# A change to a kernel

A Trainium2 kernel in Tile for eight cores. Each change is traced through the code before it is run; then its result is given, and at the end why.

## The inputs

From the reference program:

~~~python
kernel_name = 'mk_xattn_ffn_d1_seqx_r2_eda8ad'
~~~

The reference program's inputs, by name, type and shape, before any split over the cores:

~~~text
x: bfloat16 [2, 2048, 512]
ctx_1024: bfloat16 [2, 77, 512]
L0_xattn_Wq: bfloat16 [512, 512]
L0_xattn_Wk: bfloat16 [512, 512]
L0_xattn_Wv: bfloat16 [512, 512]
L0_xattn_Wp: bfloat16 [512, 512]
L0_xattn_bp: bfloat16 [512]
L0_xattn_lq1: bfloat16 [16]
L0_xattn_lk1: bfloat16 [16]
L0_xattn_lq2: bfloat16 [16]
L0_xattn_lk2: bfloat16 [16]
L0_xattn_subln_w: bfloat16 [32]
L0_ffn_gate_w: bfloat16 [8, 512]
L0_ffn_w_gate: bfloat16 [8, 2048, 512]
L0_ffn_w_up: bfloat16 [8, 2048, 512]
L0_ffn_w_down: bfloat16 [8, 512, 2048]
~~~

## The kernel

This version passes the check below. Parts that the changes do not touch are left out, as marked.

~~~python
import contextlib
import math
import concourse.bass as bass
from concourse import mybir
from concourse.kernels.custom_comms.mesh import (
    tile_mesh_allgather_device,
    tile_mesh_alltoall_device,
)
F32 = mybir.dt.float32
BF = mybir.dt.bfloat16
I32 = mybir.dt.int32
I16 = mybir.dt.int16
ALU = mybir.AluOpType
ACTF = mybir.ActivationFunctionType
AX = mybir.AxisListType
PE, DVE, ACTE, POOL = (getattr(mybir.EngineType, n) for n in ("PE", "DVE", "Activation", "Pool"))
GROUPS = [list(range(8))]
LAM_INIT = 0.8 - 0.6 * math.exp(-0.3 * 4)
EPS = 1e-5
C8 = ("core_a", "core_b", "hbm")
def input_shard_spec():
    return {
        "x": (None, C8, None),
        "L0_ffn_w_gate": (C8, None, None),
        "L0_ffn_w_up": (C8, None, None),
        "L0_ffn_w_down": (C8, None, None),
    }
def kernel(tc, ins, outs):
    nc = tc.nc
    out = outs[0]
    with (
        tc.sbuf_pool(name="const", bufs=1) as cp,
        tc.sbuf_pool(name="work", bufs=2) as wp,
        tc.sbuf_pool(name="one", bufs=1) as op,
        tc.psum_pool(name="psum", bufs=3) as pp,
    ):
        Kernel(tc, nc, ins, out, cp, wp, op, pp).run()
class Side:
    def __init__(self, *gens):
        self.gens = list(gens)
    def step(self, n=1):
        while n > 0 and self.gens:
            try:
                next(self.gens[0])
                n -= 1
            except StopIteration:
                self.gens.pop(0)
    def drain(self):
        self.step(1 << 30)
def drive(main, side, rate):
    acc = 0.0
    for own in main:
        acc += rate if own is None else own
        n = int(acc)
        acc -= n
        side.step(n)
class Kernel:
    def __init__(self, tc, nc, ins, out, cp, wp, op, pp):
        self.tc, self.nc, self.ins, self.out = tc, nc, ins, out
        self.cp, self.wp, self.op, self.pp = cp, wp, op, pp
    def big(self, dt=F32, n=1024, name="big"):
        return self.pp.tile([128, n], dt, tag="big", bufs=2, name=name)
    def sm(self, dt=F32, name="sm"):
        return self.pp.tile([128, 512], dt, tag="sm", bufs=1, name=name)
    def py(self, dt=F32, name="py"):
        return self.pp.tile([128, 512], dt, tag="py", bufs=1, name=name)
    def rt(self, n=512, dt=F32, name="rt"):
        return self.pp.tile([128, n], dt, tag="rt", bufs=2, name=name)
    def run(self):
        self.idx, self.gt, self.xint, self.xnt, self.pt, self.rows, self.xn, self.rcv, self.ev = ({} for _ in range(9))
        self.x2 = [[None, None], [None, None]]
        self.xn2 = [None, None]
        self.afft = [None, None]
        self.turn = False
        self.nc.scalar.preload_act_table_set("natural_log_exp_and_others")
        self.load()
        prep = self.prep()
        with self.tc.manual_schedule(engines={PE, DVE, ACTE, POOL}):
            self.start(prep)
        o = self.att_o(0)
        self.emit(self.exp0, prep, self.att_qt_g(1))
        for _ in range(3):
            next(o)
        self.emit(self.att_q(1))
        for _ in range(3):
            next(o)
        m = self.att_s(1)
        with self.tc.issue_after(self.scaled):
            for _ in range(2):
                next(m)
        self.emit(o)
        self.exchange(0)
        with self.tc.issue_after(self.mid):
            for _ in range(2):
                next(m)
        with self.tc.issue_after(self.split):
            self.emit(m)
        r = self.route(0)
        next(r)
        with self.tc.issue_after(self.cast):
            self.emit(self.values(1))
        self.emit(r, self.att_m_g(1), self.att_exp(1))
        o, f = self.att_o(1), self.ffn(0)
        next(o)
        next(o)
        self.gather_dma(0)
        with self.tc.issue_after(self.fetch):
            self.clear()
        self.warm(6, after=self.last, into=self.py())
        self.gather(0)
        next(f)
        next(f)
        self.emit(o, self.exchange_g(1), self.route(1))
        self.gather_dma(1)
        for _ in range(18):
            next(f)
        with self.tc.issue_after(self.down):
            self.gather(1)
        self.emit(f, self.combine(0, 0), self.combine(0, 1), self.ffn(1))
    def emit(self, *gens):
        for g in gens:
            for _ in g:
                pass
    def start(self, prep):
        self.spare = self.rt
        self.consts()
        self.warm(10)
        self.emit(self.att_ln(0))
        self.nc.scalar.activation(out=self.gc[:], in_=self.gw[:], func=ACTF.Copy, accum_out=self.gs[:])
        self.selector(1)
        self.ctx_t()
        self.warm(3)
        self.att_qt(0)
        self.front()
        next(prep)
        next(prep)
        self.emit(self.keys_g(1))
        self.att_m(0)
        self.exp0 = self.att_exp(0)
        next(self.exp0)
        next(self.exp0)
        self.emit(self.att_ln(1), self.values(0))
        self.emit(self.consts_route())
    def att_m_g(self, b):
        self.att_m(b)
        yield
    def front(self):
        q, m, k0, k1 = self.att_q(0), self.att_s(0), self.keys_g(0, (0,)), self.keys_g(0, (1,))
        next(k0)
        next(q)
        self.emit(k0)
        next(q)
        next(m)
        self.emit(k1)
        for _ in range(4):
            next(q)
            next(m)
        next(m)
    def selector(self, b):
        (self.nc.vector if b == 0 else self.nc.gpsimd).tensor_scalar(
            out=self.kaug[b][96:128, :, :, :].rearrange("p c h k -> p (c h) k")[:, 0:32, :],
            in0=self.ident[96:128, 96:128].unsqueeze(2).broadcast_to([32, 32, 77]),
            scalar1=-1.0, scalar2=None, op0=ALU.mult)
    def ln1_alt(self, b):
        nc, wp, x = self.nc, self.wp, self.xs[b]
        xn = self.xn[b] = wp.tile([128, 2, 512], BF, name="xn")
        sm = wp.tile([128, 2, 2], F32, name="lasm", bufs=1)
        for j in range(2):
            nc.scalar.activation(out=xn[:, j, :], in_=x[:, j, :], func=ACTF.Copy, accum_out=sm[:, 0, j:j + 1])
            yield
        for j in range(2):
            nc.scalar.activation(out=xn[:, j, :], in_=x[:, j, :], func=ACTF.Square, accum_out=sm[:, 1, j:j + 1])
            yield
        nc.gpsimd.tensor_scalar(out=sm[:], in0=sm[:], scalar1=1.0 / 512, scalar2=None, op0=ALU.mult)
        m2 = wp.tile([128, 2], F32, name="lam2", bufs=1)
        nc.gpsimd.tensor_tensor(out=m2[:], in0=sm[:, 0, :], in1=sm[:, 0, :], op=ALU.mult)
        nc.gpsimd.tensor_tensor(out=m2[:], in0=sm[:, 1, :], in1=m2[:], op=ALU.subtract)
        nc.gpsimd.tensor_scalar(out=m2[:], in0=m2[:], scalar1=0.0, scalar2=None, op0=ALU.max)
        yield
        yield
        rs = wp.tile([128, 2], F32, name="lnrs")
        nc.scalar.activation(out=rs[:], in_=m2[:], func=ACTF.Ln, bias=self.epst[:, 0:1])
        nc.scalar.activation(out=rs[:], in_=rs[:], func=ACTF.Exp, scale=-0.5)
        nb = wp.tile([128, 2], F32, name="lanb", bufs=1)
        nc.gpsimd.tensor_tensor(out=nb[:], in0=sm[:, 0, :], in1=rs[:], op=ALU.mult)
        nc.gpsimd.tensor_scalar(out=nb[:], in0=nb[:], scalar1=-1.0, scalar2=None, op0=ALU.mult)
        yield
        yield
        for j in range(2):
            nc.scalar.activation(out=xn[:, j, :], in_=x[:, j, :], func=ACTF.Identity, scale=rs[:, j:j + 1], bias=nb[:, j:j + 1])
            yield
    def warm(self, n, into=None, after=None):
        nc = self.nc
        ps = self.rt() if into is None else into
        for i in range(n):
            if i == 0 and after is not None:
                nc.tensor.matmul(ps[:, 0:after.shape[-1]], lhsT=self.zero[:, 0:128], rhs=after, start=True, stop=True)
            else:
                nc.tensor.matmul(ps[:], lhsT=self.zero[:, 0:128], rhs=self.zero[:], start=True, stop=True)
    def load(self):
        nc, cp, ins = self.nc, self.cp, self.ins
        self.xs = [cp.tile([128, 2, 512], BF, name=f"x{b}") for b in range(2)]
        self.ctx = cp.tile([77, 2, 512], BF, name="ctx")
        wall = self.op.tile([128, 4, 4, 512], BF, name="wall", tag="b16", bufs=3)
        self.wt = {n: wall[:, i, :, :] for i, n in enumerate(["Wq", "Wk", "Wv", "Wp"])}
        def ldx(b):
            nc.sync.dma_start(out=self.xs[b][:], in_=ins["x"][b, :, :].rearrange("(p j) d -> p j d", j=2))
        def ldw(n):
            nc.sync.dma_start_transpose(out=self.wt[n], in_=ins["L0_xattn_" + n][:, :])
        nc.scalar.dma_start(out=self.ctx[:], in_=ins["ctx_1024"].rearrange("b k d -> k b d"))
        self.gw = cp.tile([8, 512], BF, name="gw")
        self.gs = cp.tile([8, 1], F32, name="gs")
        self.gc = self.op.tile([8, 512], F32, name="gc", tag="abc")
        nc.scalar.dma_start(out=self.gw[:], in_=ins["L0_ffn_gate_w"][:, :])
        ldx(0)
        ldw("Wk")
        ldw("Wq")
        ldx(1)
        ldw("Wv")
        self.bp = cp.tile([1, 512], BF, name="bp")
        nc.sync.dma_start(out=self.bp[:], in_=ins["L0_xattn_bp"][:].unsqueeze(0))
        self.lv = cp.tile([1, 4, 16], BF, name="lv")
        for i, n in enumerate(["lq1", "lk1", "lq2", "lk2"]):
            nc.sync.dma_start(out=self.lv[:, i, :], in_=ins["L0_xattn_" + n][:].unsqueeze(0))
        self.sub = cp.tile([1, 32], BF, name="sub")
        nc.sync.dma_start(out=self.sub[:], in_=ins["L0_xattn_subln_w"][:].unsqueeze(0))
        ldw("Wp")
        self.wg = cp.tile([128, 4, 2048], BF, name="wg")
        self.wu = cp.tile([128, 4, 2048], BF, name="wu")
        self.wd = cp.tile([128, 16, 512], BF, name="wd")
        nc.sync.dma_start_transpose(out=self.wg[:], in_=ins["L0_ffn_w_gate"][0, :, :])
        nc.sync.dma_start_transpose(out=self.wu[:], in_=ins["L0_ffn_w_up"][0, :, :])
        nc.sync.dma_start_transpose(out=self.wd[:], in_=ins["L0_ffn_w_down"][0, :, :])
        self.agd = [nc.dram_tensor(f"agd{b}", [1024, 1024], BF) for b in range(2)]
        self.dense = [[nc.dram_tensor(f"dense{b}{h}", [2048, 256], BF) for h in range(2)] for b in range(2)]
        self.zero = cp.tile([128, 512], BF, name="zero")
    def consts(self):
        nc, cp = self.nc, self.cp
        nc.vector.memset(self.zero[:], 0.0)
        self.epst = cp.tile([128, 1], F32, name="epst")
        nc.vector.memset(self.epst[:], EPS)
        idf = cp.tile([128, 128], BF, name="idf")
        nc.gpsimd.memset(idf[:], 0.0)
        nc.gpsimd.affine_select(out=idf[:], in_=idf[:], compare_op=ALU.not_equal, fill=1.0,
                                base=0, pattern=[[-1, 128]], channel_multiplier=1)
        self.ident = idf
        self.maskk = cp.tile([96, 6], BF, name="maskk")
        nc.gpsimd.memset(self.maskk[:], 1.0)
        nc.gpsimd.affine_select(out=self.maskk[:], in_=self.maskk[:], compare_op=ALU.is_ge, fill=0.0,
                                base=0, pattern=[[-16, 6]], channel_multiplier=1)
        nc.gpsimd.affine_select(out=self.maskk[:], in_=self.maskk[:], compare_op=ALU.is_ge, fill=0.0,
                                base=15, pattern=[[16, 6]], channel_multiplier=-1)
        self.onesf = cp.tile([1, 128], F32, name="onesf")
        nc.gpsimd.memset(self.onesf[:], 1.0)
        self.vaug = {}
        for b in range(2):
            self.vaug[b] = cp.tile([77, 16, 33], BF, name=f"vaug{b}")
            nc.gpsimd.memset(self.vaug[b][:, :, 32:33], 1.0)
        self.ones = cp.tile([128, 128], BF, name="ones")
        nc.gpsimd.memset(self.ones[:], 1.0)
        self.kaug, self.qaug = [], []
        for b in range(2):
            q = [cp.tile([128, 3, 256], BF, name=f"qaug{b}{h}") for h in range(2)]
            nc.gpsimd.memset(q[1][0:96, 2, :], 0.0)
            self.qaug.append(q)
            k = cp.tile([128, 6, 6, 77], BF, name=f"kaug{b}")
            nc.gpsimd.memset(k[0:96, 5, 0:2, :], 0.0)
            self.kaug.append(k)
        self.selector(0)
    def consts_route(self):
        nc, cp = self.nc, self.cp
        gc = self.gc
        self.ghl = self.op.tile([8, 2, 512], BF, name="ghl", tag="junk")
        nc.gpsimd.tensor_scalar(out=self.gs[:], in0=self.gs[:], scalar1=-1.0 / 512, scalar2=None, op0=ALU.mult)
        nc.gpsimd.tensor_scalar(out=gc[:], in0=self.gw[:], scalar1=self.gs[:, 0:1], scalar2=None, op0=ALU.add)
        nc.gpsimd.tensor_copy(out=self.ghl[:, 0, :], in_=gc[:])
        nc.gpsimd.tensor_tensor(out=self.ghl[:, 1, :], in0=gc[:], in1=self.ghl[:, 0, :], op=ALU.subtract)
        self.ones1 = cp.tile([128, 128], BF, name="ones1")
        nc.gpsimd.memset(self.ones1[:], 1.0)
        nc.gpsimd.memset(self.ones1[0:1, :], 0.0)
        self.tri = cp.tile([128, 128], BF, name="tri")
# ... lines 282 to 284 left out
        self.iotap = cp.tile([128, 1], F32, name="iotap")
        nc.gpsimd.iota(self.iotap[:], pattern=[[0, 1]], base=0, channel_multiplier=1,
                       allow_small_or_imprecise_dtypes=True)
        self.iota1 = cp.tile([128, 128], BF, name="iota1")
        nc.gpsimd.iota(self.iota1[:], pattern=[[1, 128]], base=1, channel_multiplier=0,
                       allow_small_or_imprecise_dtypes=True)
        self.k128 = cp.tile([128, 5], F32, name="k128")
        nc.gpsimd.iota(self.k128[:], pattern=[[128, 5]], base=0, channel_multiplier=0,
                       allow_small_or_imprecise_dtypes=True)
        self.mult = cp.tile([128, 3], F32, name="mult")
# ... lines 295 to 297 left out
        for b in range(2):
            v = cp.tile([128, 16, 5], BF, name=f"v5{b}")
# ... lines 300 to 305 left out
    def prep(self):
        nc, cp = self.nc, self.cp
        lp = cp.tile([1, 2, 16], F32, name="lp")
        for i in range(2):
            nc.gpsimd.tensor_tensor(out=lp[:, i, :], in0=self.lv[:, 2 * i, :], in1=self.lv[:, 2 * i + 1, :], op=ALU.mult)
        ls = cp.tile([1, 2], F32, name="ls")
# ... lines 312 to 314 left out
        subr = cp.tile([1, 4, 32], F32, name="subr")
# ... lines 316 to 318 left out
        nl = cp.tile([1, 1], F32, name="nl")
# ... lines 320 to 326 left out
        ns = cp.tile([128, 2], F32, name="ns")
# ... lines 328 to 331 left out
    def gate_t(self):
        nc = self.nc
        pg = self.big(dt=BF, n=512)
        for d in range(4):
            for i in range(2):
                o = (d * 2 + i) * 8
                nc.tensor.transpose(pg[:, o:o + 8], self.ghl[:, i, d * 128:(d + 1) * 128], self.ident[0:8, 0:8])
        self.gwt = self.cp.tile([128, 8, 8], BF, name="gwt")
        nc.vector.tensor_copy(out=self.gwt[:].rearrange("p a b -> p (a b)"), in_=pg[:, 0:64])
    def ctx_t(self):
        nc, cp = self.nc, self.cp
        ctxt = self.ctxt = cp.tile([128, 4, 2, 77], BF, name="ctxt")
        for b in range(2):
            ps = self.ab(0, BF)
            for d in range(4):
                nc.tensor.transpose(ps[:, d * 80:d * 80 + 77], self.ctx[:, b, d * 128:(d + 1) * 128],
                                    self.ident[0:77, 0:77])
            nc.scalar.copy(out=ctxt[:, :, b, :], in_=ps[:, 0:320].rearrange("p (d k) -> p d k", d=4)[:, :, 0:77])
    def keys(self, b):
        for _ in self.keys_g(b):
            pass
    def keys_g(self, b, gs=(0, 1)):
        nc = self.nc
        for g in gs:
# ... lines 356 to 364 left out
            if pool:
                ks = self.wp.tile([96, 3, 77], BF, name="ks")
                v = ps[:, 0:3 * w].rearrange("p (c k) -> p c k", c=3)[:, :, 0:77]
                for r, cs in ((96, slice(0, 2)), (32, slice(2, 3))) if g else ((96, slice(0, 3)),):
                    nc.scalar.copy(out=ks[0:r, cs, :], in_=v[0:r, cs, :])
            yield
            for i in range(3):
                c = 3 * g + i
                nh = 6 if c < 5 else 2
                rows = nh * 16
                src = ks[0:rows, i, :] if pool else ps[0:rows, i * w:i * w + 77]
                (nc.gpsimd if pool else nc.vector).tensor_tensor(
                    out=self.kaug[b][0:rows, c, 0:nh, :], in0=src.unsqueeze(1).broadcast_to([rows, nh, 77]),
                    in1=self.maskk[0:rows, 0:nh].unsqueeze(2).broadcast_to([rows, nh, 77]), op=ALU.mult)
                if not pool:
                    yield
    def values(self, b):
        nc = self.nc
        v = self.vaug[b]
        ps = self.rt()
        for d in range(4):
            nc.tensor.matmul(ps[0:77, :], lhsT=self.ctxt[:, d, b, :], rhs=self.wt["Wv"][:, d, :], start=d == 0, stop=d == 3)
        yield
        (nc.scalar.copy if b else nc.vector.tensor_copy)(out=v[:, :, 0:32], in_=ps[0:77, :].rearrange("p (h d) -> p h d", d=32))
        yield
    def layernorm(self, src, dst, split=False, dve=False):
        nc, wp = self.nc, self.wp
        mv = wp.tile([128, 2, 2], F32, name="lnmv")
        st = wp.tile([128, 2, 6], F32, name="lnst")
        for j in range(2):
            nc.vector.bn_stats(out=st[:, j, :], in_=src[j])
        for j in range(2):
            nc.vector.bn_aggr(out=mv[:, j, :], in_=st[:, j, :])
        if dve:
            ve = wp.tile([128, 2], F32, name="lnve")
            nc.vector.tensor_scalar(out=ve[:], in0=mv[:, :, 1], scalar1=EPS, scalar2=None, op0=ALU.add)
            rs = self.rsqrt(ve[:], 2)
        else:
            rs = wp.tile([128, 2], F32, name="lnrs")
# ... lines 404 to 406 left out
        if split:
            nb = wp.tile([128, 1], F32, name="lnnb")
            nc.vector.scalar_tensor_tensor(out=nb[:], in0=mv[:, 1, 0:1], scalar=-1.0, in1=rs[:, 1:2], op0=ALU.mult, op1=ALU.mult)
        for j in range(2):
            if split and j:
                nc.scalar.activation(out=dst[j], in_=src[j], func=ACTF.Identity, scale=rs[:, j:j + 1], bias=nb[:, 0:1])
            else:
                nc.vector.tensor_scalar(out=dst[j], in0=src[j], scalar1=mv[:, j, 0:1], scalar2=rs[:, j:j + 1],
                                        op0=ALU.subtract, op1=ALU.mult)
        yield
    def rsqrt(self, x, n):
        nc, wp = self.nc, self.wp
        h = wp.tile([128, n], I32, name=f"rqh{n}", bufs=1)
        nc.vector.tensor_scalar(out=h[:], in0=x.bitcast(I32), scalar1=1, scalar2=None, op0=ALU.logical_shift_right)
        y = wp.tile([128, n], I32, name=f"rqy{n}", bufs=1)
        nc.vector.tensor_scalar(out=y[:], in0=h[:], scalar1=-1.0, scalar2=float(0x5F3759DF), op0=ALU.mult, op1=ALU.add)
        y = y[:].bitcast(F32)
        t = wp.tile([128, n], F32, name=f"rqt{n}", bufs=1)
        for _ in range(2):
            nc.vector.tensor_tensor(out=t[:], in0=y, in1=y, op=ALU.mult)
            nc.vector.scalar_tensor_tensor(out=t[:], in0=t[:], scalar=-0.5, in1=x, op0=ALU.mult, op1=ALU.mult)
            ny = wp.tile([128, n], F32, name=f"rqo{n}")
            nc.vector.scalar_tensor_tensor(out=ny[:], in0=t[:], scalar=1.5, in1=y, op0=ALU.add, op1=ALU.mult)
            y = ny[:]
        return y
    def transpose4(self, src, dst, scale=None, ps=None, act=False):
        nc = self.nc
        if ps is None:
            ps = self.sm(dt=BF)
        for d in range(4):
            nc.tensor.transpose(ps[:, d * 128:(d + 1) * 128], src[:, d * 128:(d + 1) * 128], self.ident[:])
        v = ps[:].rearrange("p (d t) -> p d t", d=4)
        if act:
            nc.scalar.activation(out=dst, in_=v, func=ACTF.Copy, scale=1.0 if scale is None else scale)
        elif scale is None:
            nc.vector.tensor_copy(out=dst, in_=v)
        else:
            nc.vector.tensor_scalar(out=dst, in0=v, scalar1=scale, scalar2=None, op0=ALU.mult)
    def spot(self, b, dt=F32):
        return self.rt(dt=dt) if b else self.big(dt=dt, n=512)
    def ab(self, b, dt=F32):
        self.turn = not self.turn
        return (self.sm if self.turn else self.py)(dt=dt) if b == 0 else self.spare(dt=dt)
    def att_ln(self, b):
        x = self.xs[b]
        xn = self.xn[b] = self.wp.tile([128, 2, 512], BF, name="xn")
        yield from self.layernorm([x[:, j, :] for j in range(2)], [xn[:, j, :] for j in range(2)], dve=b == 1)
    def att_qt(self, b):
        for _ in self.att_qt_g(b):
            pass
    def att_qt_g(self, b):
        xnt = self.xnt[b] = self.wp.tile([128, 4, 256], BF, name="xnt")
        for j in range(2):
            self.transpose4(self.xn[b][:, j, :], xnt[:, :, j * 128:(j + 1) * 128], ps=self.ab(b, BF), act=b == 0 and j == 0)
            yield
    def att_q(self, b):
        nc, qa, xnt = self.nc, self.qaug[b], self.xnt[b]
        for c in range(6):
            rows = 96 if c < 5 else 32
            ps = self.ab(b)
            for d in range(4):
                nc.tensor.matmul(ps[0:rows, 0:256], lhsT=self.wt["Wq"][:, d, c * 96:c * 96 + rows],
                                 rhs=xnt[:, d, :], start=d == 0, stop=d == 3)
            nc.scalar.activation(out=qa[c // 3][0:rows, c % 3, :], in_=ps[0:rows, 0:256], func=ACTF.Copy, scale=0.25)
            yield
    def att_s(self, b):
        nc, qa, ka = self.nc, self.qaug[b], self.kaug[b]
        mx = self.mx = self.wp.tile([128, 2, 32], BF, name="mx")
# ... lines 475 to 497 left out
                    def pend(ps=ps, j=j, c=c, nh=nh, n=n):
                        nc.vector.tensor_reduce(out=mx[:, j, c * 6:c * 6 + nh],
                                                in_=ps[:, 0:n].rearrange("p (h k) -> p h k", h=nh), axis=AX.X, op=ALU.max)
# ... lines 501 to 503 left out
    def att_m(self, b):
        nc, qa = self.nc, self.qaug[b]
        for h in range(2):
            pm = self.ab(b, BF)
            for j in range(2):
                nc.tensor.transpose(pm[96:128, j * 128:(j + 1) * 128], self.mx[:, j, :], self.ident[:])
            src = pm[96:128, 0:256].unsqueeze(1).broadcast_to([32, 3, 256])
            if h:
                nc.scalar.copy(out=qa[1][96:128, :, :], in_=src)
            else:
                nc.vector.tensor_copy(out=qa[0][96:128, :, :], in_=src)
    def att_exp(self, b):
        nc, qa, ka = self.nc, self.qaug[b], self.kaug[b]
        pt = self.pt[b] = self.op.tile([77, 32, 256], BF, name="pt", tag="b16", bufs=3)
        for g in (0, 4, 1, 5, 2, 6, 3, 7):
            ps = self.big()
            for i in range(4):
                h = 4 * g + i
                c, hh = h // 6, h % 6
                nc.tensor.matmul(ps[0:77, i * 256:(i + 1) * 256], lhsT=ka[:, c, hh, :], rhs=qa[c // 3][:, c % 3, :],
                                 start=True, stop=True, skip_group_check=True)
            nc.scalar.activation(out=pt[:, 4 * g:4 * g + 4, :].rearrange("p a f -> p (a f)"), in_=ps[0:77, :], func=ACTF.Exp)
            yield
    def att_o(self, b):
        nc, wp, cp = self.nc, self.wp, self.cp
        x, pt = self.xs[b], self.pt[b]
        xn2 = self.xn2[b] = cp.tile([128, 2, 512], BF, name=f"xn2_{b}")
        xn2t = wp.tile([128, 4, 256], BF, name="xn2t", bufs=1)
        atts = [wp.tile([128, 512], BF, name="att") for _ in range(2)]
# ... lines 533 to 550 left out
        def s1(n):
            r2 = wp.tile([128, 2, 4], F32, name="r2")
            cc = wp.tile([128, 2, 4], F32, name="cc")
            u = wp.tile([128, 2, 4, 32], F32, name="u", bufs=4)
            e1 = wp.tile([128, 2, 4], F32, name="e1", bufs=4)
            w = 2 // len(st[n])
            for i, p in enumerate(st[n]):
                ks = slice(i * w, (i + 1) * w)
                nc.vector.reciprocal(out=r2[:, ks], in_=p[:, :, :, 1, 32])
                nc.vector.scalar_tensor_tensor(out=cc[:, ks], in0=p[:, :, :, 0, 32], scalar=self.neglam, in1=r2[:, ks],
                                               op0=ALU.mult, op1=ALU.mult)
                nc.vector.tensor_tensor(out=u[:, ks], in0=p[:, :, :, 1, 0:32],
                                        in1=cc[:, ks].unsqueeze(3).broadcast_to([128, w, 4, 32]), op=ALU.mult)
                nc.vector.tensor_tensor(out=u[:, ks], in0=u[:, ks], in1=p[:, :, :, 0, 0:32], op=ALU.add)
                nc.scalar.activation(out=e1[:, ks], in_=p[:, :, :, 0, 32], func=ACTF.Square, scale=math.sqrt(EPS))
            uf = u[:].rearrange("p k h d -> p (k h) d")
            sq = wp.tile([128, 8, 32], BF, name="sq", bufs=3)
# ... lines 568 to 570 left out
        def s2(n):
            uf, e1, sq = st[n]
            ms = wp.tile([128, 8], F32, name="ms", bufs=3)
# ... lines 574 to 583 left out
        attt = [wp.tile([128, 4, 128], BF, name="attt") for _ in range(2)]
        pys, ex = {}, wp.tile([128, 2, 8], F32, name="ex")
        sme = wp.tile([128, 2], F32, name="sme")
        mvs = wp.tile([128, 2, 2], F32, name="lnmv")
        rss, pls, nbs = {}, {}, {}
        xb = wp.tile([128, 2, 512], BF, name="xn")
        def s3(n):
            j, half = un[n]
            uf, ms = st[n]
            t = nc.vector.tensor_tensor(out=atts[j][:, half * 256:(half + 1) * 256].rearrange("p (h d) -> p h d", d=32),
                                        in0=uf, in1=ms.unsqueeze(2).broadcast_to([128, 8, 32]), op=ALU.mult)
            self.scaled = t.ins
        def tr(n):
            j, half = un[n]
            ps = self.rt(dt=BF)
            for i in range(2):
                o = (half * 2 + i) * 128
                nc.tensor.transpose(ps[:, i * 128:(i + 1) * 128], atts[j][:, o:o + 128], self.ident[:])
            nc.scalar.activation(out=attt[j][:, half * 2:half * 2 + 2, :], in_=ps[:, 0:256].rearrange("p (d t) -> p d t", d=2),
                                 func=ACTF.Copy, scale=self.subs)
        def base(j):
            py = pys[j] = self.sm() if j else self.py()
            nc.tensor.matmul(py[:], lhsT=self.ident[:], rhs=x[:, j, :], start=True, stop=False)
            nc.tensor.matmul(py[:], lhsT=self.ones[0:1, :], rhs=self.bp[:], start=False, stop=False)
        def proj(j, half):
            for d in (2 * half, 2 * half + 1):
                nc.tensor.matmul(pys[j][:], lhsT=attt[j][:, d, :], rhs=self.wt["Wp"][:, d, :], start=False, stop=d == 3)
        def stats(j):
            sts = wp.tile([128, 6], F32, name="lnst")
            x2 = self.x2[b][j] = cp.tile([128, 512], F32, name=f"x2_{b}_{j}")
# ... lines 614 to 619 left out
            if b:
                if j:
                    ve = wp.tile([128, 2], F32, name="lnve")
# ... lines 623 to 626 left out
            rss[j] = rs = wp.tile([128, 1], F32, name="lnrs1")[:, 0:1]
            nc.scalar.activation(out=rs, in_=mvs[:, j, 1:2], func=ACTF.Ln, bias=self.epst[:, 0:1])
            nc.scalar.activation(out=rs, in_=rs, func=ACTF.Exp, scale=-0.5)
        def logits(j):
# ... lines 631 to 644 left out
            nm = wp.tile([128, n], F32, name=f"nm{n}")
            nc.vector.tensor_reduce(out=nm[:], in_=pl[:, 0:8 * n].rearrange("p (j e) -> p j e", j=n), axis=AX.X, op=ALU.max)
            nb = wp.tile([128, n], F32, name=f"nmb{n}")
# ... lines 648 to 650 left out
        def gate(j):
            nc.scalar.activation(out=ex[:, j, :], in_=pls[j][:, b * j * 8:b * j * 8 + 8], func=ACTF.Exp, scale=rss[j], bias=nbs[j],
                                 accum_out=sme[:, j:j + 1])
        def units(n):
            s2(n)
            s3(n)
            tr(n)
# ... lines 658 to 692 left out
        if b:
            gate(0)
        gate(1)
        yield
        nc.vector.reciprocal(out=sme[:], in_=sme[:])
        nc.vector.tensor_tensor(out=ex[:], in0=ex[:], in1=sme[:].unsqueeze(2).broadcast_to([128, 2, 8]), op=ALU.mult)
        sp = wp.tile([128, 2, 8, 3], BF, name="sp")
        nc.vector.tensor_copy(out=sp[:, :, :, 0], in_=ex[:])
        r1 = wp.tile([128, 2, 8], F32, name="r1")
        nc.vector.tensor_tensor(out=r1[:], in0=ex[:], in1=sp[:, :, :, 0], op=ALU.subtract)
        nc.vector.tensor_copy(out=sp[:, :, :, 1], in_=r1[:])
        self.split = nc.vector.tensor_tensor(out=sp[:, :, :, 2], in0=r1[:], in1=sp[:, :, :, 1], op=ALU.subtract).ins
        yield
        pa = self.spot(b, BF)
        for j in range(2):
            nc.tensor.transpose(pa[0:24, j * 128:(j + 1) * 128], sp[:, j, :, :].rearrange("p e s -> p (e s)"), self.ident[:])
        af = cp.tile([24, 256], BF, name=f"afft{b}")
        nc.vector.tensor_copy(out=af[:].rearrange("p (t j) -> p j t", j=2),
                              in_=pa[0:24, 0:256].rearrange("p (j t) -> p j t", j=2))
        self.afft[b] = af
        for j in range(2):
            nm = wp.tile([128, 1], F32, name="lnnm")
            nc.vector.scalar_tensor_tensor(out=nm[:], in0=mvs[:, j, 0:1], scalar=-1.0, in1=rss[j], op0=ALU.mult, op1=ALU.mult)
            nc.scalar.activation(out=xn2[:, j, :], in_=self.x2[b][j][:], func=ACTF.Identity, scale=rss[j], bias=nm[:, 0:1])
        yield
    def exchange(self, b):
        tc, cp = self.tc, self.cp
        rows = cp.tile([3, 8, 256], BF, name=f"rows{b}")
        tile_mesh_alltoall_device(tc, rows[:], self.afft[b][:], "R (S s) t -> S s R t", sizes={"s": 3}, replica_groups=GROUPS)
        tile_mesh_allgather_device(tc, self.agd[b][:, :], self.xn2[b][:].rearrange("p j d -> p (j d)"),
                                   "R p f -> S (R p) f", replica_groups=GROUPS)
        self.rows[b] = rows
    def exchange_g(self, b):
        self.exchange(b)
        for _ in range(6):
            yield
    def route(self, b):
        nc, wp, cp = self.nc, self.wp, self.cp
        rows = self.rows[b][:].rearrange("s r t -> s (r t)")
        abc = self.op.tile([128, 2048], F32, name="abc")
        junk = self.op.tile([128, 2, 1024], mybir.dt.int8, name="junk")
        cnts = {}
        if b == 0:
            wide = self.big()
            halves = [(0, self.sm()[:]), (1, self.py()[:]), (2, wide[:, 0:512]), (3, wide[:, 512:1024])]
            for k, ps in halves:
                mm = nc.tensor.matmul(ps, lhsT=self.ones[0:3, :], rhs=rows[:, k * 512:(k + 1) * 512], start=True, stop=True)
            self.cast = mm.ins
            t = self.mult[:, 0:1]
            sg = cnts[1] = wp.tile([128, 1], F32, name="sgn")
            nc.scalar.activation(out=junk[:, 1, :], in_=wide[:], func=ACTF.Sign, scale=-1.0, bias=t, accum_out=sg[:])
            c2 = wp.tile([128, 2], F32, name="cnt2", bufs=1)
            for k, ps in halves[:2]:
                nc.vector.tensor_scalar(out=junk[:, 0, k * 512:(k + 1) * 512], in0=ps, scalar1=t, scalar2=0.0,
                                        op0=ALU.is_ge, op1=ALU.add, accum_out=c2[:, k:k + 1])
            cnt = cnts[0] = wp.tile([128, 1], F32, name="cnt")
            nc.vector.tensor_tensor(out=cnt[:], in0=c2[:, 0:1], in1=c2[:, 1:2], op=ALU.add)
        else:
            for k in range(4):
                ps = self.ab(b)
                nc.tensor.matmul(ps[:], lhsT=self.ones[0:3, :], rhs=rows[:, k * 512:(k + 1) * 512], start=True, stop=True)
                if k % 2:
                    nc.scalar.copy(out=abc[:, k * 512:(k + 1) * 512], in_=ps[:])
                else:
                    nc.vector.tensor_copy(out=abc[:, k * 512:(k + 1) * 512], in_=ps[:])
        yield
        lo = None
        t = self.mult[:, 0:1]
        for k in range(3):
            if b == 0 and k == 0:
                cnt, sg = cnts[0], cnts[1]
            else:
                cnt = wp.tile([128, 1], F32, name="cnt")
                nc.vector.tensor_scalar(out=junk[:, 0, :], in0=abc[:, 0:1024], scalar1=t, scalar2=0.0, op0=ALU.is_ge, op1=ALU.add,
                                        accum_out=cnt[:])
                sg = wp.tile([128, 1], F32, name="sgn")
                nc.scalar.activation(out=junk[:, 1, :], in_=abc[:, 1024:2048], func=ACTF.Sign, scale=-1.0, bias=t, accum_out=sg[:])
            base = self.mult[:, 1:2]
            if k == 1:
                base = wp.tile([128, 1], F32, name="base")
                nc.vector.tensor_tensor(out=base[:], in0=self.mult[:, 2:3], in1=lo[:], op=ALU.add)
                base = base[:, 0:1]
            yield
            val = wp.tile([128, 1], BF, name="val")
            nc.vector.scalar_tensor_tensor(out=val[:], in0=cnt[:], scalar=2.0, in1=sg[:], op0=ALU.mult, op1=ALU.is_ge)
            pn = self.rt() if k == 0 else self.ab(b)
            nc.tensor.matmul(pn[:, 0:1], lhsT=self.ones1[:], rhs=val[:], start=True, stop=True)
            if k == 0:
                if b == 0:
                    nc.scalar.copy(out=abc[:, 1024:2048], in_=wide[:])
                    for n, ps in halves[:2]:
                        nc.vector.tensor_copy(out=abc[:, n * 512:(n + 1) * 512], in_=ps)
                pc = self.ab(b)
                for c in range(16):
                    nc.tensor.matmul(pc[:, c * 3:(c + 1) * 3], lhsT=rows[:, c * 128:(c + 1) * 128], rhs=self.ident[0:3, 0:3],
                                     start=True, stop=True, skip_group_check=True)
                pcv = pc[:, 0:48].rearrange("p (c s) -> p c s", s=3)
                v5 = self.v5[b]
                nc.vector.tensor_copy(out=v5[:, :, 2:5], in_=pcv)
                acol = wp.tile([128, 16], F32, name="acol")
                nc.vector.tensor_reduce(out=acol[:], in_=pcv, axis=AX.X, op=ALU.add)
            yield
            step = 2.0 ** (-7 * (k + 1))
            if k < 2:
                nt = wp.tile([128, 1], F32, name="thr")
                nc.vector.tensor_scalar(out=nt[:], in0=pn[:, 0:1], scalar1=step, scalar2=base, op0=ALU.mult, op1=ALU.add)
                t = nt[:, 0:1]
            nlo = wp.tile([128, 1], F32, name="lo")
            nc.vector.tensor_scalar(out=nlo[:], in0=pn[:, 0:1], scalar1=step, scalar2=lo[:, 0:1] if k else 0.0,
                                    op0=ALU.mult, op1=ALU.add)
            lo = nlo
        hi = wp.tile([128, 1], F32, name="hi")
        nc.vector.tensor_scalar(out=hi[:], in0=lo[:], scalar1=2.0 ** -21, scalar2=None, op0=ALU.add)
        mask = wp.tile([128, 2, 16], BF, name="mask")
        nc.vector.tensor_scalar(out=mask[:, 1, :], in0=acol[:], scalar1=lo[:, 0:1], scalar2=None, op0=ALU.is_ge)
        nc.vector.tensor_scalar(out=mask[:, 0, :], in0=acol[:], scalar1=hi[:, 0:1], scalar2=None, op0=ALU.is_gt)
        nc.vector.tensor_tensor(out=mask[:, 1, :], in0=mask[:, 1, :], in1=mask[:, 0, :], op=ALU.subtract)
        mask = mask[:].rearrange("p a c -> p (a c)")
        inc = wp.tile([128, 32], F32, name="inc")
        nc.vector.tensor_tensor_scan(out=inc[:], data0=self.ones[:, 0:32], data1=mask, initial=0.0,
                                     op0=ALU.mult, op1=ALU.add)
        ee = wp.tile([128, 32], BF, name="ee")
        nc.vector.tensor_tensor(out=ee[:], in0=inc[:], in1=mask, op=ALU.subtract)
        pq = self.ab(b)
        nc.tensor.matmul(pq[:, 0:32], lhsT=self.tri[:], rhs=mask, start=True, stop=False)
        nc.tensor.matmul(pq[:, 0:32], lhsT=self.ones[:], rhs=ee[:], start=False, stop=True)
        yield
        q2 = wp.tile([128, 32], F32, name="q2")
        nc.vector.tensor_tensor(out=q2[:], in0=pq[:, 0:32], in1=mask, op=ALU.mult)
        q = wp.tile([128, 16], F32, name="q")
        nc.vector.tensor_tensor(out=q[:], in0=q2[:, 0:16], in1=q2[:, 16:32], op=ALU.add)
        ge = wp.tile([128, 16, 5], BF, name="ge")
        nc.vector.tensor_tensor(out=ge[:], in0=q[:].unsqueeze(2).broadcast_to([128, 16, 5]),
                                in1=self.k128[:].unsqueeze(1).broadcast_to([128, 16, 5]), op=ALU.is_gt)
        ks = wp.tile([128, 16], F32, name="ksum")
        nc.vector.tensor_reduce(out=ks[:], in_=ge[:, :, 1:4], axis=AX.X, op=ALU.add)
        r = wp.tile([128, 16], F32, name="rr")
        nc.vector.scalar_tensor_tensor(out=r[:], in0=ks[:], scalar=-128.0, in1=q[:], op0=ALU.mult, op1=ALU.add)
        ohk = wp.tile([128, 16, 4], BF, name="ohk")
        nc.vector.tensor_tensor(out=ohk[:], in0=ge[:, :, 0:4], in1=ge[:, :, 1:5], op=ALU.subtract)
        vk = wp.tile([128, 16, 4, 5], BF, name="vk")
        nc.vector.tensor_tensor(out=vk[:], in0=ohk[:].unsqueeze(3).broadcast_to([128, 16, 4, 5]),
                                in1=v5[:].unsqueeze(2).broadcast_to([128, 16, 4, 5]), op=ALU.mult)
        pslot = self.ab(b)
        ohs = wp.tile([128, 16, 128], BF, name="oh", bufs=1)
        for c in range(16):
            (nc.gpsimd if c % 4 == 1 else nc.vector).tensor_scalar(out=ohs[:, c, :], in0=self.iota1[:], scalar1=r[:, c:c + 1], scalar2=None, op0=ALU.is_equal)
            nc.tensor.matmul(pslot[:, 0:20], lhsT=ohs[:, c, :], rhs=vk[:, c, :, :].rearrange("p k v -> p (k v)"),
                             start=c == 0, stop=c == 15)
            if c % 4 == 3:
                yield
        pv = pslot[:, 0:20].rearrange("p (k v) -> p k v", v=5)
        self.last = ohs[:, 15, :]
        self.idx[b] = cp.tile([128, 4], I32, name=f"idx{b}")
        with nc.allow_low_precision("exact small integers"):
            nc.vector.tensor_reduce(out=self.idx[b][:], in_=pv[:, :, 0:2], axis=AX.X, op=ALU.add)
        self.gt[b] = cp.tile([128, 4], F32, name=f"gt{b}")
        nc.vector.tensor_reduce(out=self.gt[b][:], in_=pv[:, :, 2:5], axis=AX.X, op=ALU.add)
    def gather_dma(self, b):
        nc = self.nc
        src = self.agd[b][:, :].rearrange("m (j d) -> (m j) d", j=2)
        self.xint[b] = self.op.tile([128, 4, 512], BF, name="xint", bufs=2)
        self.xin = []
        for k in range(4):
            xin = self.wp.tile([128, 512], BF, name="xin", bufs=4)
            self.fetch = nc.gpsimd.indirect_dma_start(out=xin[:], out_offset=None, in_=src,
                                         in_offset=bass.IndirectOffsetOnAxis(ap=self.idx[b][:, k:k + 1], axis=0))
            self.xin.append(xin)
        self.fetch = self.fetch.ins
    def gather(self, b):
        for k in range(4):
            self.transpose4(self.xin[k], self.xint[b][:, :, k * 128:(k + 1) * 128], ps=self.ab(b, BF))
    def clear(self):
        for b in range(2):
            for h in range(2):
                self.nc.gpsimd.dma_start(out=self.dense[b][h][:, :].rearrange("(p g e) d -> p g (e d)", p=128, e=2),
                                       in_=self.zero[:].unsqueeze(1).broadcast_to([128, 8, 512]))
    def ffn(self, b):
        nc, wp = self.nc, self.wp
        ht = self.op.tile([128, 16, 512], BF, name="ht", tag="b16", bufs=3)
        def up(ps, i, t0, t1):
            for w, o in ((self.wg, 0), (self.wu, 512)):
                for d in range(4):
                    nc.tensor.matmul(ps[:, o + t0:o + t1], lhsT=w[:, d, i * 128:(i + 1) * 128], rhs=self.xint[b][:, d, t0:t1],
                                     start=d == 0, stop=d == 3, skip_group_check=b == 0)
        first = []
        if b == 0:
            first = [self.big(), self.big()]
            for h in range(2):
                for i in range(2):
                    up(first[i], i, h * 256, (h + 1) * 256)
        for i in range(16):
            if i < len(first):
                ps = first[i]
            else:
                ps = self.big()
                up(ps, i, 0, 512)
            sg = wp.tile([128, 512], BF, name="sg", bufs=2)
            nc.scalar.activation(out=sg[:], in_=ps[:, 0:512], func=ACTF.Silu)
            nc.vector.tensor_tensor(out=ht[:, i, :], in0=ps[:, 512:1024], in1=sg[:], op=ALU.mult)
            yield
        rcv = self.rcv[b] = self.op.tile([128, 2, 8, 512], BF, name="rcv", tag="b16", bufs=3)
        ev = self.ev[b] = self.op.tile([128, 2, 8, 512], BF, name="ev", tag="b16", bufs=3)
        with contextlib.ExitStack() as stack:
            for hf in range(2):
                scat = []
                for k in range(4):
                    ps = self.py() if k % 2 else self.sm()
                    for i in range(16):
                        mm = nc.tensor.matmul(ps[:, 0:256], lhsT=ht[:, i, k * 128:(k + 1) * 128],
                                              rhs=self.wd[:, i, hf * 256:(hf + 1) * 256], start=i == 0, stop=i == 15)
                    self.down = mm.ins
                    y = wp.tile([128, 256], BF, name="y", bufs=4)
                    nc.scalar.activation(out=y[:], in_=ps[:, 0:256], func=ACTF.Copy, scale=self.gt[b][:, k:k + 1])
                    sc = nc.gpsimd.indirect_dma_start(out=self.dense[b][hf][:, :],
                                                      out_offset=bass.IndirectOffsetOnAxis(ap=self.idx[b][:, k:k + 1], axis=0),
                                                      in_=y[:], in_offset=None)
                    for old in scat:
                        self.tc.declare_no_dep(sc.ins, old.ins, reason="disjoint rows")
                    scat.append(sc)
                    yield
                if b == 0:
                    self.a2a(b, hf)
                else:
                    if hf == 0:
                        self.cc = stack.enter_context(self.tc.collective(replica_groups=GROUPS, shared_outs=[rcv[:], ev[:]], sems=4))
                    else:
                        yield from self.combine(1, 0)
                    src = self.dense[b][hf][:, :].rearrange("(m j) d -> m (j d)", j=2)
                    inc = self.cc.remote_dma_broadcast_einops(rcv[:, hf, :, :], src, remote_sem=self.cc.sems[hf],
                                                              rearrange="R (S p) f -> S p R f")
                    self.cc.wait_inc(self.cc.sems[hf], inc, acquire=[rcv[:, hf, :, :]])
            if b == 1:
                yield from self.combine(1, 1)
    def a2a(self, b, hf):
        tc, rcv = self.tc, self.rcv[b][:, hf, :, :]
        tile_mesh_alltoall_device(tc, rcv, self.dense[b][hf][:, :].rearrange("(m j) d -> m (j d)", j=2),
                                  "R (S p) f -> S p R f", replica_groups=GROUPS)
    def combine(self, b, hf):
        nc, tc, rcv, ev = self.nc, self.tc, self.rcv[b][:, hf, :, :], self.ev[b][:, hf, :, :]
        for _ in range(2):
            yield
        ps = self.rt()
        for r in range(8):
            nc.tensor.matmul(ps[:], lhsT=self.ident[:], rhs=rcv[:, r, :], start=r == 0, stop=r == 7)
        o = self.op.tile([128, 512], BF, name="o", bufs=2)
        for j in range(2):
            nc.vector.tensor_tensor(out=o[:, j * 256:(j + 1) * 256], in0=ps[:, j * 256:(j + 1) * 256],
                                    in1=self.x2[b][j][:, hf * 256:(hf + 1) * 256], op=ALU.add)
        if b == 0:
            tile_mesh_allgather_device(tc, ev, o[:], "R p f -> S p R f", replica_groups=GROUPS)
        else:
            cc = self.cc
            inc = cc.remote_dma_broadcast_einops(ev, o[:], remote_sem=cc.sems[2 + hf], repeat="R p f -> S p R f")
            cc.wait_inc(cc.sems[2 + hf], inc, acquire=[ev])
        dst = self.out[b, :, hf * 256:(hf + 1) * 256].rearrange("(r p j) d -> p r j d", r=8, p=128)
        for j in range(2):
            (nc.scalar if j and b else nc.sync).dma_start(out=dst[:, :, j, :], in_=ev[:, :, j * 256:(j + 1) * 256])
~~~

## The check

Each version is built for the chip and then run in the instruction-level simulator with its race detector on. The run must end, and the outputs must be finite and agree with the reference within bounds. A version can fail by a data race, a semaphore race, a deadlock, NaN or inf, wrong values, a read of memory that it has not written, or a refusal by the build. The simulator fills memory that was never written with NaN and refuses most reads of bytes that still belong to an earlier tile. Tile gives a tile its slot at its first write; tiles of one tag take their slots in the order in which the code first writes them, while other ready work may be reordered; a deadlock over slots is found when the kernel is built.

## Change 1, to the kernel above

~~~diff
--- before.py
+++ after.py
@@ -1,6 +1,7 @@
 import contextlib
 import math
 import concourse.bass as bass
+from concourse.libnrt import PhysicalAddress, get_dma_mask_from_physical, logical_to_physical_core_id
 from concourse import mybir
 from concourse.kernels.custom_comms.mesh import (
     tile_mesh_allgather_device,
@@ -107,7 +108,6 @@
         with self.tc.issue_after(self.fetch):
             self.clear()
         self.warm(6, after=self.last, into=self.py())
-        self.gather(0)
         next(f)
         next(f)
         self.emit(o, self.exchange_g(1), self.route(1))
@@ -859,8 +859,8 @@
                                          in_offset=bass.IndirectOffsetOnAxis(ap=self.idx[b][:, k:k + 1], axis=0))
             self.xin.append(xin)
         self.fetch = self.fetch.ins
-    def gather(self, b):
-        for k in range(4):
+    def gather(self, b, ks=range(4)):
+        for k in ks:
             self.transpose4(self.xin[k], self.xint[b][:, :, k * 128:(k + 1) * 128], ps=self.ab(b, BF))
     def clear(self):
         for b in range(2):
@@ -878,9 +878,11 @@
         first = []
         if b == 0:
             first = [self.big(), self.big()]
-            for h in range(2):
-                for i in range(2):
-                    up(first[i], i, h * 256, (h + 1) * 256)
+            for k in range(4):
+                self.gather(0, (k,))
+                if k % 2:
+                    for i in range(2):
+                        up(first[i], i, (k - 1) * 128, (k + 1) * 128)
         for i in range(16):
             if i < len(first):
                 ps = first[i]
@@ -916,14 +918,23 @@
                 else:
                     if hf == 0:
                         self.cc = stack.enter_context(self.tc.collective(replica_groups=GROUPS, shared_outs=[rcv[:], ev[:]], sems=4))
-                    else:
-                        yield from self.combine(1, 0)
                     src = self.dense[b][hf][:, :].rearrange("(m j) d -> m (j d)", j=2)
                     inc = self.cc.remote_dma_broadcast_einops(rcv[:, hf, :, :], src, remote_sem=self.cc.sems[hf],
                                                               rearrange="R (S p) f -> S p R f")
                     self.cc.wait_inc(self.cc.sems[hf], inc, acquire=[rcv[:, hf, :, :]])
             if b == 1:
-                yield from self.combine(1, 1)
+                for hf in range(2):
+                    yield from self.combine(1, hf)
+    def collect(self, hf, dst, src):
+        cc, sem, total = self.cc, self.cc.sems[2 + hf], 0
+        for arm in self.tc.SwitchCoreId([POOL]):
+            rank = arm.logical % 8
+            cores = [logical_to_physical_core_id(arm.logical - rank + r, arm.node_id_4) for r in range(8)]
+            masks = [get_dma_mask_from_physical(c, cores[0]) for c in cores]
+            pa = PhysicalAddress.from_phys(cores[0], node_id=arm.node_id_4)
+            cc.remote_dma(dst[:, rank, :], src, remote_sem=sem, pid=pa.pnc, routing_id=pa.rid, dma_engine_mask=masks[rank])
+            if rank == 0:
+                cc.wait_inc(sem, sum(bin(m).count("1") for m in masks), acquire=[dst])
     def a2a(self, b, hf):
         tc, rcv = self.tc, self.rcv[b][:, hf, :, :]
         tile_mesh_alltoall_device(tc, rcv, self.dense[b][hf][:, :].rearrange("(m j) d -> m (j d)", j=2),
@@ -942,9 +953,7 @@
         if b == 0:
             tile_mesh_allgather_device(tc, ev, o[:], "R p f -> S p R f", replica_groups=GROUPS)
         else:
-            cc = self.cc
-            inc = cc.remote_dma_broadcast_einops(ev, o[:], remote_sem=cc.sems[2 + hf], repeat="R p f -> S p R f")
-            cc.wait_inc(cc.sems[2 + hf], inc, acquire=[ev])
+            self.collect(hf, ev, o[:])
         dst = self.out[b, :, hf * 256:(hf + 1) * 256].rearrange("(r p j) d -> p r j d", r=8, p=128)
         for j in range(2):
             (nc.scalar if j and b else nc.sync).dma_start(out=dst[:, :, j, :], in_=ev[:, :, j * 256:(j + 1) * 256])
~~~

### Trace

1. The diff, in order.
 - A new import: `PhysicalAddress, get_dma_mask_from_physical, logical_to_physical_core_id`.
 - `run`: `self.gather(0)` goes from between `warm(6, ...)` and the first `next(f)`.
 - `gather` takes `ks`; it touches `xin`, `xint[b]` and the sm/py or rt PSUM tags.
 - `ffn`, b=0: gathers are interleaved with the `up` groups on two `big` tiles.
 - `ffn`, b=1: `combine(1, 0)` moves behind the hf=1 broadcast and its wait.
 - New `collect(hf, dst, src)`: a switch per core on POOL, one `remote_dma` per core, a wait on `sems[2 + hf]`.
 - `combine`, b=1: the broadcast of `o` into `ev` and its wait give way to `self.collect(hf, ev, o[:])`.

2. Do the moved gathers still use batch 0's fetches? `self.xin` is rebuilt by each `gather_dma`. `gather_dma(0)` runs, then `clear`, `warm`, and the first `next(f)`, which runs the whole `first` block up to the yield after i=0. `gather_dma(1)` comes only after the emit of `o`, the exchange and route(1). So `self.xin[k]`, k=0..3, are batch 0's tiles, and `xint[0]` was made in `gather_dma(0)`. This closes. `self.gather(1)` in `run` uses the default range and is unchanged.

3. Does `up` read columns not yet transposed?
 - k=0: `gather(0, (0,))` writes `xint[0][:, :, 0:128]`.
 - k=1: it writes 128:256, and `up(first[i], i, 0, 256)` follows for i=0,1.
 - k=2: 256:384 is written and no matmul is issued.
 - k=3: 384:512 is written and `up(first[i], i, 256, 512)` follows.

 Every column has its writer before its reader in the code, under the same tile, so Tile draws the dependency. The column ranges equal the former `h * 256` ranges.

4. PSUM groups. A `big` tile of 1024 fp32 is 4096 bytes, two 2 KiB banks: gate in 0:512, up in 512:1024. For one i, gate columns 0:256 accumulate d=0..3 and finish before the up columns start. Later, start=True on columns 256:512 clears the bits of the same bank, not its data; the Trainium skill's PSUM page gives that rule. The first half's group has finished by then and is only read afterwards. The transposes go to sm/py, other banks. No open sum is lost.

5. Can the new order stall on slots? `first` now names both `big` tiles before the gathers, but a slot is given at first write, which is at k=1. The gathers alternate sm and py: four toggles of `self.turn`, as before, so later users see the same parity. Each transpose tile's only reader is its `tensor_copy` into `xint`, which waits for nothing from `up`. py is first taken by `warm`, whose matmuls wait only on `self.last`. No cycle shows in the printed lines; att_o's omitted lines cannot be judged.

6. The move of `combine(1, 0)`. Formerly it sat before the hf=1 broadcast; now both `rcv` broadcasts and waits on `sems[0]` and `sems[1]` come first, then combine(1,0), combine(1,1). `rcv[:, 0]` is acquired before combine(1,0) reads it, `rcv[:, 1]` before combine(1,1). Both loops stay inside the `ExitStack`, so `self.cc` is still open. The order is the same on all cores. This only delays work.

7. `collect`, rank 0. `rank = arm.logical % 8` is 0; `cores` has eight physical ids. Rank 0 sends `o` with shape [128, 512] into `dst[:, 0, :]`, shape [128, 512], on `cores[0]`, itself. It then waits on `sem` for the sum of the bits of eight masks, with `acquire=[dst]`. Whether each of those transfers adds one per mask bit is a matter of the builder, and the Trainium skill does not say. The sum at least covers all eight senders with the masks they pass.

8. `collect`, rank 3. `cores[0]` is again the group's first core, `pa` is built from `cores[0]`, and the transfer goes to `dst[:, 3, :]` there. `if rank == 0` is false, so no wait is issued. Rank 7 does the same with `dst[:, 7, :]`. `total` is unused, and no loop over destinations exists: each arm issues exactly one transfer.

9. So who writes `ev` on ranks 1 to 7? The removed line was `remote_dma_broadcast_einops(ev, o[:], ..., repeat="R p f -> S p R f")`, which delivered every rank's `o` to every core. Its replacement delivers eight slices to core 0 only. On ranks 1..7 no printed instruction writes `ev[:, :, hf, ...]` for b=1; `self.ev[1]` has no other writer, since `combine(0, ...)` uses `self.ev[0]`.

10. Is it read there? After `collect` returns, outside any arm, every core runs `dma_start(out=dst[:, :, j, :], in_=ev[:, :, j * 256:(j + 1) * 256])` for j=0 and 1. No rank condition guards it. Ranks 1..7 therefore read all eight slices of an `ev` that nothing filled.

11. What do those bytes hold? The tag `b16` has three slots of 16384 bytes per partition: wall 4·4·512·2, pt 32·256·2, ht 16·512·2, rcv and ev 2·8·512·2. The order of first writes among them gives nine tiles for three slots, so ev of batch 1 sits in a reused slot, for instance batch 0's `ev` if the slots rotate. On ranks 1..7 the bytes thus still belong to an earlier tile, which the simulator refuses to have read. Could `shared_outs=[rcv[:], ev[:]]` fill them? It names the buffers that peers may write; no data transfer stands in it. If it only re-owned the bytes as unwritten, the read would be one of unwritten memory, a neighbouring form of the same fault.

12. Is there a race ahead of it? Ranks 1..7 lack the wait, but nothing arrives at their `ev` either, so their reads race with no write. On rank 0 the eight writes go to disjoint slices and the wait precedes the output DMAs. Semaphores 2 and 3 are separate per hf, and the transfers increment them only at core 0. No race or semaphore mix appears from the printed lines.

13. Weighing. The interleaved gathers and the delayed combine hold. The fault is the all-to-all delivery turned into a delivery to rank 0 while all eight ranks still store `ev`. It is met on every schedule, at the first output DMA of combine(1, 0) on a rank other than 0. The forecast is a refused read of another tile's bytes, with NaN or stale values in those ranks' outputs as lesser alternatives. A pass remains possible only if the check looks at the first core alone and does not object to the other ranks' reads.

Verdict before the run: it reads memory that it has not written, or goes out of bounds (chance of passing: 27 in 100).

### Result

The version read memory that it had not written, or went out of bounds.

~~~text
concourse.bass_interp.WorkerFailure: Worker process crashed during simulation: 2 (exit code 1), 3 (exit code 1), 4 (exit code 1), 5 (exit code 1), 6 (exit code 1), 7 (exit code 1), 8 (exit code 1)
Worker 2 raised RuntimeError: Attempt to read data for sbuf tensor ev_2248 (id: 315) accessed memory that's potentially conflicting with
- ev_1801 (line 897, id: 286)
(The other workers' errors are in this exception's `raised`, and on stderr.)
~~~

## Trying a fix

Steps 9 to 11 found it: workers 2 to 8 are ranks 1 to 7, `ev_2248` is batch 1's `ev`, and `ev_1801` is the earlier tile on its bytes. Each rank that stores `ev` needs eight arrivals and its own wait; gating the store would leave seven outputs incomplete.

~~~diff
--- before.py
+++ after.py
@@ -931,9 +931,10 @@
             rank = arm.logical % 8
             cores = [logical_to_physical_core_id(arm.logical - rank + r, arm.node_id_4) for r in range(8)]
-            masks = [get_dma_mask_from_physical(c, cores[0]) for c in cores]
-            pa = PhysicalAddress.from_phys(cores[0], node_id=arm.node_id_4)
-            cc.remote_dma(dst[:, rank, :], src, remote_sem=sem, pid=pa.pnc, routing_id=pa.rid, dma_engine_mask=masks[rank])
-            if rank == 0:
-                cc.wait_inc(sem, sum(bin(m).count("1") for m in masks), acquire=[dst])
+            masks = [get_dma_mask_from_physical(c, cores[rank]) for c in cores]
+            for peer in cores:
+                pa = PhysicalAddress.from_phys(peer, node_id=arm.node_id_4)
+                cc.remote_dma(dst[:, rank, :], src, remote_sem=sem, pid=pa.pnc, routing_id=pa.rid,
+                              dma_engine_mask=get_dma_mask_from_physical(cores[rank], peer))
+            cc.wait_inc(sem, sum(bin(m).count("1") for m in masks), acquire=[dst])
     def a2a(self, b, hf):
         tc, rcv = self.tc, self.rcv[b][:, hf, :, :]
~~~

Every rank now sends its `o` to all eight cores, into the slice of its own rank, and every arm announces the sum of the masks of the eight transfers that arrive there. The output DMAs then wait for filled slices on all ranks. The new risks are the argument order and bit count of the masks toward other destinations, and eight sends in one arm where one stood. A second fault in the collective's readiness rules may also have been hidden. Chance of passing: 66 in 100.

The patched version passed the check.

The run confirms that with eight arrivals at every core the refused read is gone; it was not run on a chip. The patch cures the fault, but gives up delivery to the first core alone. In "needs eight arrivals and its own wait", the second half is right only of the announcement: `wait_inc` executes no wait in the arm, but declares a count for which the later read of `ev` waits. Where the count is announced in the arms, each arm that receives must announce it: the join pads an arm that announced less, so with rank 0's announcement alone the padding, not the arrivals, could let the other ranks read.

## Why change 1 failed

The rule that a read needs a write of that tile first comes from the message and the stated check. Before the change, `remote_dma_broadcast_einops(ev, o[:], ..., repeat="R p f -> S p R f")` protected the stores by pushing each core's `o` to every core. On a chip the unrepaired code would, by its lines, store leftover bytes as those cores' batch 1 results (not run).

The trace in hindsight. Steps 8 to 11 decided it: one destination, no rank guard on the stores, a reused `b16` slot; step 11 also named batch 0's `ev` as a possible former owner, as the message does. False in its mechanism, though the order it concludes holds: step 12's "the wait precedes the output DMAs" treats `wait_inc` as an executed wait; it only declares a count, and the later reads of the acquired `ev` wait for it. Step 6's "broadcasts and waits" and step 7's "It then waits on `sem`" have the same slip. Step 12's "Ranks 1..7 lack the wait" is false as well: a read of `ev` after the join waits on every core for the largest count over the arms, and the join pads the arms that announced less, so the seven cores do not hang but go on to the read. Step 9's `ev[:, :, hf, ...]` misplaces the index, since `hf` is the second dimension of the tile. Step 5's "wait only on `self.last`" leaves out that `py` has one slot, so `warm` must also wait for the former `py` tile to be released. Step 11's nine tiles recount correctly: wall, two pt, two ht, two rcv, two ev. The slot guess was hedged and the message settles it. Step 7 left the count per mask bit open; no arithmetic printed settles it, though the patched version, which announces its counts by the same sum of mask bits, passed. Steps 5 and 12 rested partly on omitted lines.

To carry over. When a broadcast to all cores becomes sends to one core, check every unguarded read of the receive buffer on the other cores for a remaining writer of that tile.
